# A change to a kernel

A Trainium2 kernel in raw Bass. Each change is traced through the code before it is run; then its result is given, and at the end why.

## The inputs

The reference program's inputs, by name, type and shape:

~~~text
x: float32 [64, 128, 256]
adj: float32 [128, 128]
L0_gnn_Wq: float32 [256, 256]
L0_gnn_Wk: float32 [256, 256]
L0_gnn_Wv: float32 [256, 256]
L1_gnn_w_qkv: float32 [256, 768]
L1_gnn_w_proj: float32 [256, 256]
L1_gnn_b_proj: float32 [256]
L1_gnn_ln_gamma: float32 [256]
L1_gnn_ln_beta: float32 [256]
~~~

## The kernel

This version passes the check below.

~~~python
import concourse.bass as bass
from concourse import mybir
from contextlib import ExitStack
def gnn_two_layer_kernel(nc, x, adj, wq0, wk0, wv0, w_qkv, w_proj, b_proj, gamma, beta, out):
    fp32 = mybir.dt.float32
    f32r = mybir.dt.float32r
    ALU = mybir.AluOpType
    ACT = mybir.ActivationFunctionType
    BATCH, N, D = x.shape
    H = 8
    HD = D // H
    S = 2
    C = D // 128
    R = 128 // HD
    J = S * C
    PAIRS = BATCH // S
    HALF = C * S * N // 2
    EPS = 1e-5
    SCALE = float(HD) ** -0.5
    MASKED = 1e30
    LOOP_FROM, LOOP_TO = 6, PAIRS - 2
    x_pairs = x.rearrange("(p s) n d -> p n s d", s=S)
    out_pairs = out.rearrange("(p s) n d -> p n s d", s=S)
    ctx = ExitStack()
    with ctx:
        def sb(name, shape, dt=fp32):
            return ctx.enter_context(nc.sbuf_tensor(name, shape, dt))
        def sem(name):
            return ctx.enter_context(nc.semaphore(name))
        wq0_sb = sb("wq0_sb", [128, C, D])
        wk0_sb = sb("wk0_sb", [128, C, D])
        wv0_sb = sb("wv0_sb", [128, C, D])
        wqkv_sb = sb("wqkv_sb", [128, C, 3 * D])
        wproj_sb = sb("wproj_sb", [128, C, D])
        adj_sb = sb("adj_sb", [N, N])
        bias_bc = sb("bias_bc", [128, D])
        bias2 = sb("bias2", [128, S, D])
        gamma_bc = sb("gamma_bc", [128, D])
        beta_bc = sb("beta_bc", [128, D])
        beta2 = sb("beta2", [128, S, D])
        ident = sb("ident", [128, 128])
        mask_sb = sb("mask_sb", [N, N])
        eps_c = sb("eps_c", [128, S])
        mhalf_c = sb("mhalf_c", [128, S])
        m_hi = sb("m_hi", [128, C, D], f32r)
        m_lo = sb("m_lo", [128, C, D], f32r)
        wu_hi = sb("wu_hi", [128, C, S, D + N], f32r)
        wu_lo = sb("wu_lo", [128, C, S, D + N], f32r)
        wqk_hi = sb("wqk_hi", [128, C, 2 * D], f32r)
        wqk_lo = sb("wqk_lo", [128, C, 2 * D], f32r)
        wv1_hi = sb("wv1_hi", [128, C, D], f32r)
        wv1_lo = sb("wv1_lo", [128, C, D], f32r)
        wp_hi = sb("wp_hi", [128, C, D], f32r)
        wp_lo = sb("wp_lo", [128, C, D], f32r)
        x_sb = [sb(f"x_sb{b}", [N, S, D]) for b in range(2)]
        xT_hi = sb("xT_hi", [128, C, S, N], f32r)
        xT_lo = sb("xT_lo", [128, C, S, N], f32r)
        v0_sb = sb("v0_sb", [N, S, D])
        relm = sb("relm", [N, S, N])
        sq_junk = sb("sq_junk", [N, S, N])
        ssq = sb("ssq", [N, S])
        rnorm = sb("rnorm", [N, S])
        y0 = sb("y0", [N, S, D])
        st0 = sb("st0", [N, S, 6])
        mv0 = sb("mv0", [N, S, 2])
        ve0 = sb("ve0", [N, S])
        rstd0 = sb("rstd0", [N, S])
        x1 = [sb(f"x1_{b}", [N, S, D]) for b in range(2)]
        x1b = [sb(f"x1b_{b}", [N, S, D]) for b in range(2)]
        x1T_hi = sb("x1T_hi", [128, C, S, N], f32r)
        x1T_lo = sb("x1T_lo", [128, C, S, N], f32r)
        qT = sb("qT", [128, C, S, N])
        kT = sb("kT", [128, C, S, N])
        v1 = [sb(f"v1_{b}", [N, S, D]) for b in range(2)]
        nmax = sb("nmax", [N, R, J])
        rsum = sb("rsum", [N, R, J])
        rinv = sb("rinv", [N, R, J])
        prob = [sb(f"prob{b}", [N, R, J, N]) for b in range(2)]
        pT = sb("pT", [N, R, J, N])
        oT_hi = sb("oT_hi", [128, S, C, N], f32r)
        oT_lo = sb("oT_lo", [128, S, C, N], f32r)
        o_sb = sb("o_sb", [N, S, D])
        ores = sb("ores", [N, S, D])
        og = sb("og", [N, S, D])
        y1 = sb("y1", [N, S, D])
        st1 = sb("st1", [N, S, 6])
        mv1 = sb("mv1", [N, S, 2])
        ve1 = sb("ve1", [N, S])
        rstd1 = sb("rstd1", [N, S])
        st2 = sb("st2", [N, S, 6])
        mv2 = sb("mv2", [N, S, 2])
        ve2 = sb("ve2", [N, S])
        rstd2 = sb("rstd2", [N, S])
        x2 = [sb(f"x2_{b}", [N, S, D]) for b in range(2)]
        score = [ctx.enter_context(nc.psum_tensor(f"score{r}", [128, J, N], fp32)) for r in range(R)]
        work = [ctx.enter_context(nc.psum_tensor(f"work{b}", [128, 512], fp32)) for b in range(4)]
        vr_bank, rt_bank, o0_bank = [work[2], work[3]], work[1], work[2]
        xT_bank, pT_bank = work[3], [work[0], work[0], work[1], work[2]]
        u_bank, ot_bank, x1T_bank, pr_bank = work[0], work[1], work[2], work[3]
        q_bank, k_bank, v1_bank = work[0], work[1], work[3]
        weights_loaded = sem("weights_loaded")
        ident_zeroed = sem("ident_zeroed")
        ident_ready = sem("ident_ready")
        pool_consts = sem("pool_consts")
        m_made = sem("m_made")
        wvT_made = sem("wvT_made")
        setup_step = sem("setup_step")
        setup_done = sem("setup_done")
        x_loaded = [sem(f"x_loaded{b}") for b in range(2)]
        x2_stored = [sem(f"x2_stored{b}") for b in range(2)]
        xT_made = sem("xT_made")
        u_made = sem("u_made")
        vr_made = [sem(f"vr_made{s}") for s in range(S)]
        rel_made = sem("rel_made")
        o0_made = sem("o0_made")
        x1T_made = sem("x1T_made")
        q_made = sem("q_made")
        k_made = sem("k_made")
        v1_made = sem("v1_made")
        scores_made = sem("scores_made")
        pT_made = [sem(f"pT_made{r}") for r in range(R)]
        oT_made = sem("oT_made")
        pr_made = sem("pr_made")
        xT_hi_done = sem("xT_hi_done")
        u_hi_done = sem("u_hi_done")
        v0_done = [sem(f"v0_done{s}") for s in range(S)]
        ssq_done = sem("ssq_done")
        x1T_hi_done = sem("x1T_hi_done")
        q_done = sem("q_done")
        k_done = sem("k_done")
        v1_done = sem("v1_done")
        exp_done = [sem(f"exp_done{r}") for r in range(R)]
        pT_done = [sem(f"pT_done{r}") for r in range(R)]
        oT_hi_done = sem("oT_hi_done")
        xT_lo_done = sem("xT_lo_done")
        u_lo_done = sem("u_lo_done")
        relm_done = [sem(f"relm_done{s}") for s in range(S)]
        y0_done = sem("y0_done")
        st0_done = sem("st0_done")
        mv0_done = sem("mv0_done")
        x1_done = sem("x1_done")
        x1T_lo_done = sem("x1T_lo_done")
        max_done = [sem(f"max_done{r}") for r in range(R)]
        rinv_done = [sem(f"rinv_done{r}") for r in range(R)]
        oT_lo_done = sem("oT_lo_done")
        o_done = sem("o_done")
        st1_done = sem("st1_done")
        mv1_done = sem("mv1_done")
        og_done = sem("og_done")
        y1_done = sem("y1_done")
        st2_done = sem("st2_done")
        mv2_done = sem("mv2_done")
        x2_done = sem("x2_done")
        rnorm_done = sem("rnorm_done")
        ve0_done = sem("ve0_done")
        rstd0_done = sem("rstd0_done")
        x1b_done = sem("x1b_done")
        prob_done = [sem(f"prob_done{r}") for r in range(R)]
        ores_done = sem("ores_done")
        ve1_done = sem("ve1_done")
        rstd1_done = sem("rstd1_done")
        ve2_done = sem("ve2_done")
        rstd2_done = sem("rstd2_done")
        def wait(eng, semaphore, count):
            if not (isinstance(count, int) and count <= 0):
                eng.wait_ge(semaphore, count)
        def counts(eng, t):
            kept = {}
            def count(c):
                if isinstance(t, int):
                    return min(t + c, PAIRS)
                if c not in kept:
                    kept[c] = eng.snap(t + c)
                return kept[c]
            return count
        def dma_count(eng, t, c, b):
            if isinstance(t, int):
                return 8 * (t + c - b) + 16
            return eng.snap(8 * t + (8 * (c - b) + 16))
        def run_steps(eng, step):
            for t in range(LOOP_FROM):
                step(t, t % 2)
            with eng.Fori(LOOP_FROM, LOOP_TO - 1, 2) as t:
                step(t, 0)
                step(t + 1, 1)
            for t in range(LOOP_TO, PAIRS + 3):
                step(t, t % 2)
        def present(t, c):
            return not isinstance(t, int) or 0 <= t + c < PAIRS
        block = ctx.enter_context(nc.Block())
        @block.sync
        def _(sp):
            for dst, src in ((adj_sb, adj),
                             (wq0_sb, wq0.rearrange("(c p) n -> p c n", p=128)),
                             (wk0_sb, wk0.rearrange("(c p) n -> p c n", p=128)),
                             (wv0_sb, wv0.rearrange("(c p) n -> p c n", p=128)),
                             (wqkv_sb, w_qkv.rearrange("(c p) n -> p c n", p=128)),
                             (wproj_sb, w_proj.rearrange("(c p) n -> p c n", p=128)),
                             (bias_bc, b_proj.rearrange("(a n) -> a n", a=1).to_broadcast([128, D])),
                             (gamma_bc, gamma.rearrange("(a n) -> a n", a=1).to_broadcast([128, D])),
                             (beta_bc, beta.rearrange("(a n) -> a n", a=1).to_broadcast([128, D]))):
                sp.dma_start(dst[:], src).then_inc(weights_loaded, 16)
            for b in range(2):
                sp.dma_start(x_sb[b][:], x_pairs[b]).then_inc(x_loaded[b], 16)
            def step(t, b):
                count = counts(sp, t)
                if present(t, 2):
                    wait(sp, y0_done, count(1))
                    sp.dma_start(x_sb[b][:], x_pairs[t + 2]).then_inc(x_loaded[b], 16)
                if present(t, -3):
                    wait(sp, x2_done, count(-2))
                    sp.dma_start(out_pairs[t - 3], x2[1 - b][:]).then_inc(x2_stored[1 - b], 16)
            run_steps(sp, step)
            for b in range(2):
                sp.wait_ge(x2_stored[b], 16 * PAIRS // 2)
        @block.gpsimd
        def _(pool):
            nc.gpsimd.memset(ident[:], 0.0).then_inc(ident_zeroed, 1)
            nc.gpsimd.memset(eps_c[:], EPS).then_inc(pool_consts, 1)
            nc.gpsimd.memset(mhalf_c[:], -0.5).then_inc(pool_consts, 1)
            pool.wait_ge(ident_zeroed, 1)
            nc.gpsimd.affine_select(out=ident[:], in_=ident[:], compare_op=ALU.not_equal, fill=1.0, base=0,
                                    pattern=[[-1, 128]], channel_multiplier=1).then_inc(ident_ready, 1)
            pool.wait_ge(pool_consts, 2)
            pool.wait_ge(setup_done, 1)
            def inv_sqrt(mv, ve, ve_done, rstd, rstd_done, mv_ready, value):
                wait(pool, mv_ready, value)
                nc.gpsimd.tensor_tensor(ve[:], mv[:, :, 1], eps_c[:], ALU.add).then_inc(ve_done, 1)
                wait(pool, ve_done, value)
                nc.gpsimd.tensor_tensor(rstd[:], ve[:], mhalf_c[:], ALU.pow).then_inc(rstd_done, 1)
            def step(t, b):
                count = counts(pool, t)
                A, B, CC = present(t, 0), present(t, -1), present(t, -2)
                def normalise(r):
                    wait(pool, rinv_done[r], count(0))
                    nc.gpsimd.tensor_tensor(prob[1 - b][:, r], prob[1 - b][:, r],
                                            rinv[:, r].unsqueeze(2).to_broadcast([N, J, N]),
                                            ALU.mult).then_inc(prob_done[r], 1)
                if B:
                    wait(pool, x1_done, count(0))
                    wait(pool, ores_done, count(-2))
                    nc.gpsimd.tensor_tensor(x1b[1 - b][:], x1[1 - b][:], beta2[:], ALU.add).then_inc(x1b_done, 1)
                if A:
                    wait(pool, ssq_done, count(1))
                    nc.gpsimd.tensor_tensor(rnorm[:], ssq[:], mhalf_c[:], ALU.pow).then_inc(rnorm_done, 1)
                if B:
                    normalise(0)
                if A:
                    inv_sqrt(mv0, ve0, ve0_done, rstd0, rstd0_done, mv0_done, count(1))
                if B:
                    normalise(1)
                    normalise(2)
                if CC:
                    wait(pool, o_done, count(-1))
                    nc.gpsimd.tensor_tensor(ores[:], o_sb[:], x1b[b][:], ALU.add).then_inc(ores_done, 1)
                    inv_sqrt(mv1, ve1, ve1_done, rstd1, rstd1_done, mv1_done, count(-1))
                if B:
                    normalise(3)
                if CC:
                    inv_sqrt(mv2, ve2, ve2_done, rstd2, rstd2_done, mv2_done, count(-1))
            run_steps(pool, step)
        @block.scalar
        def _(act):
            act.wait_ge(setup_done, 1)
            def copy_xT(count):
                wait(act, xT_made, count(2))
                nc.scalar.copy(xT_hi[:].rearrange("p c s n -> p (c s n)"), xT_bank[:]).then_inc(xT_hi_done, 1)
            def copy_u(count):
                wait(act, u_made, count(2))
                nc.scalar.copy(wu_hi[:, :, :, D:D + N],
                               u_bank[:].rearrange("p (c s n) -> p c s n", c=C, s=S)).then_inc(u_hi_done, 1)
            def step(t, b):
                count = counts(act, t)
                A, B, CC, NEXT = present(t, 0), present(t, -1), present(t, -2), present(t, 1)
                def copy_v0(s):
                    wait(act, relm_done[s], count(1))
                    wait(act, o0_made, count(0))
                    nc.scalar.copy(v0_sb[:, s], vr_bank[s][:, 0:D]).then_inc(v0_done[s], 1)
                def copy_pT(r):
                    wait(act, pT_made[r], count(-1))
                    wait(act, oT_made, count(-2))
                    nc.scalar.copy(pT[:, r].rearrange("p j n -> p (j n)"), pT_bank[r][:]).then_inc(pT_done[r], 1)
                def exps(r):
                    wait(act, max_done[r], count(0))
                    wait(act, pT_made[r], count(-2))
                    for j in range(J):
                        last = nc.scalar.activation(prob[1 - b][:, r, j], score[r][:, j], ACT.Exp,
                                                    bias=nmax[:, r, j:j + 1], scale=-1.0,
                                                    accum_out=rsum[:, r, j:j + 1])
                    last.then_inc(exp_done[r], 1)
                if B:
                    wait(act, v1_made, count(0))
                    wait(act, oT_made, count(-2))
                    nc.scalar.copy(v1[1 - b][:].rearrange("p s n -> p (s n)"), v1_bank[:]).then_inc(v1_done, 1)
                if A:
                    copy_v0(0)
                    copy_v0(1)
                    wait(act, rel_made, count(1))
                    for s in range(S):
                        last = nc.scalar.activation(sq_junk[:, s], rt_bank[:, s * N:(s + 1) * N], ACT.Square,
                                                    accum_out=ssq[:, s:s + 1])
                    last.then_inc(ssq_done, 1)
                if CC:
                    copy_pT(0)
                if B:
                    exps(0)
                if NEXT:
                    copy_xT(count)
                if CC:
                    copy_pT(1)
                    copy_pT(2)
                    copy_pT(3)
                if B:
                    exps(1)
                if NEXT:
                    copy_u(count)
                if CC:
                    wait(act, oT_made, count(-1))
                    wait(act, pr_made, count(-2))
                    nc.scalar.copy(oT_hi[:].rearrange("p s c n -> p (s c n)"), ot_bank[:]).then_inc(oT_hi_done, 1)
                if A:
                    wait(act, x1T_made, count(1))
                    nc.scalar.copy(x1T_hi[:].rearrange("p c s n -> p (c s n)"), x1T_bank[:]).then_inc(x1T_hi_done, 1)
                if B:
                    exps(2)
                    exps(3)
                if A:
                    wait(act, q_made, count(1))
                    nc.scalar.copy(qT[:].rearrange("p c s n -> p (c s n)"), q_bank[:]).then_inc(q_done, 1)
                    wait(act, k_made, count(1))
                    nc.scalar.copy(kT[:].rearrange("p c s n -> p (c s n)"), k_bank[:]).then_inc(k_done, 1)
            copy_xT(lambda c: 1)
            copy_u(lambda c: 1)
            run_steps(act, step)
        @block.vector
        def _(dve):
            steps = [0]
            def in_turn(instruction):
                steps[0] += 1
                instruction.then_inc(setup_step, 1)
                dve.wait_ge(setup_step, steps[0])
            def split(hi, lo, full):
                in_turn(nc.vector.tensor_copy(hi, full))
                in_turn(nc.vector.tensor_tensor(lo, full, hi.bitcast(fp32), ALU.subtract))
            dve.wait_ge(weights_loaded, 9 * 16)
            dve.wait_ge(ident_ready, 1)
            nc.vector.tensor_scalar(mask_sb[:], adj_sb[:], 0.0, MASKED, ALU.is_equal, ALU.mult)
            nc.vector.tensor_copy(bias2[:], bias_bc[:].unsqueeze(1).to_broadcast([128, S, D]))
            nc.vector.tensor_copy(beta2[:], beta_bc[:].unsqueeze(1).to_broadcast([128, S, D]))
            in_turn(nc.vector.tensor_scalar(wqkv_sb[:, :, 0:D], wqkv_sb[:, :, 0:D], -SCALE, None, ALU.mult))
            split(wqk_hi[:], wqk_lo[:], wqkv_sb[:, :, 0:2 * D])
            split(wv1_hi[:], wv1_lo[:], wqkv_sb[:, :, 2 * D:3 * D])
            split(wp_hi[:], wp_lo[:], wproj_sb[:])
            dve.wait_ge(m_made, 1)
            split(m_hi[:], m_lo[:], work[0][:].rearrange("p (c n) -> p c n", c=C))
            dve.wait_ge(wvT_made, 1)
            for s in range(S):
                split(wu_hi[:, :, s, 0:D], wu_lo[:, :, s, 0:D], work[1][:].rearrange("p (c n) -> p c n", c=C))
            nc.vector.memset(st0[:], 0.0).then_inc(setup_done, 1)
            def split_xT(value):
                wait(dve, xT_hi_done, value)
                nc.vector.tensor_tensor(xT_lo[:].rearrange("p c s n -> p (c s n)"), xT_bank[:],
                                        xT_hi[:].bitcast(fp32).rearrange("p c s n -> p (c s n)"),
                                        ALU.subtract).then_inc(xT_lo_done, 1)
            def split_u(value):
                wait(dve, u_hi_done, value)
                nc.vector.tensor_tensor(wu_lo[:, :, :, D:D + N],
                                        u_bank[:].rearrange("p (c s n) -> p c s n", c=C, s=S),
                                        wu_hi[:, :, :, D:D + N].bitcast(fp32), ALU.subtract).then_inc(u_lo_done, 1)
            split_xT(1)
            split_u(1)
            def step(t, b):
                count = counts(dve, t)
                def norm_stats(y, st, mv, st_done, mv_done, value):
                    for s in range(S):
                        last = nc.vector.bn_stats(st[:, s], y[:, s])
                    last.then_inc(st_done, 1)
                    dve.wait_ge(setup_done, 1)
                    wait(dve, st_done, value)
                    for s in range(S):
                        last = nc.vector.bn_aggr(mv[:, s], st[:, s])
                    last.then_inc(mv_done, 1)
                def maxes(r):
                    dve.wait_ge(setup_done, 1)
                    if r == 0:
                        wait(dve, scores_made, count(0))
                    wait(dve, exp_done[r], count(-1))
                    for j in range(J):
                        last = nc.vector.tensor_tensor_reduce(out=score[r][:, j], in0=score[r][:, j], in1=mask_sb[:],
                                                              scale=1.0, scalar=3e38, op0=ALU.add, op1=ALU.min,
                                                              accum_out=nmax[:, r, j:j + 1])
                    last.then_inc(max_done[r], 1)
                def inverses(r):
                    wait(dve, exp_done[r], count(0))
                    wait(dve, prob_done[r], count(-1))
                    nc.vector.reciprocal(rinv[:, r], rsum[:, r]).then_inc(rinv_done[r], 1)
                def mask_rel(s):
                    wait(dve, vr_made[s], count(1))
                    nc.vector.tensor_tensor(relm[:, s], vr_bank[s][:, D:D + N], adj_sb[:],
                                            ALU.mult).then_inc(relm_done[s], 1)
                A, B, CC, NEXT = present(t, 0), present(t, -1), present(t, -2), present(t, 1)
                if A:
                    mask_rel(0)
                if present(t, -3):
                    wait(dve, rstd2_done, count(-2))
                    wait(dve, x2_stored[1 - b], dma_count(dve, t, -5, 1 - b))
                    for s in range(S):
                        last = nc.vector.tensor_scalar(x2[1 - b][:, s], y1[:, s], mv2[:, s, 0:1], rstd2[:, s:s + 1],
                                                       ALU.subtract, ALU.mult)
                    last.then_inc(x2_done, 1)
                if B:
                    maxes(0)
                if A:
                    mask_rel(1)
                if B:
                    maxes(1)
                if A:
                    wait(dve, o0_made, count(1))
                    wait(dve, rnorm_done, count(1))
                    for s in range(S):
                        last = nc.vector.scalar_tensor_tensor(y0[:, s], o0_bank[:, s * D:(s + 1) * D], rnorm[:, s:s + 1],
                                                              x_sb[b][:, s], ALU.mult, ALU.add)
                    last.then_inc(y0_done, 1)
                    wait(dve, y0_done, count(1))
                    norm_stats(y0, st0, mv0, st0_done, mv0_done, count(1))
                if B:
                    inverses(0)
                    maxes(2)
                if NEXT:
                    split_xT(count(2))
                if B:
                    maxes(3)
                if A:
                    wait(dve, rstd0_done, count(1))
                    wait(dve, x1b_done, count(-1))
                    for s in range(S):
                        last = nc.vector.tensor_scalar(x1[b][:, s], y0[:, s], mv0[:, s, 0:1], rstd0[:, s:s + 1],
                                                       ALU.subtract, ALU.mult)
                    last.then_inc(x1_done, 1)
                if NEXT:
                    split_u(count(2))
                if B:
                    inverses(1)
                if CC:
                    wait(dve, oT_hi_done, count(-1))
                    nc.vector.tensor_tensor(oT_lo[:].rearrange("p s c n -> p (s c n)"), ot_bank[:],
                                            oT_hi[:].bitcast(fp32).rearrange("p s c n -> p (s c n)"),
                                            ALU.subtract).then_inc(oT_lo_done, 1)
                if A:
                    wait(dve, x1T_hi_done, count(1))
                    nc.vector.tensor_tensor(x1T_lo[:].rearrange("p c s n -> p (c s n)"), x1T_bank[:],
                                            x1T_hi[:].bitcast(fp32).rearrange("p c s n -> p (c s n)"),
                                            ALU.subtract).then_inc(x1T_lo_done, 1)
                if CC:
                    wait(dve, pr_made, count(-1))
                    wait(dve, ores_done, count(-2))
                    nc.vector.tensor_tensor(o_sb[:].rearrange("p s n -> p (s n)"), pr_bank[:],
                                            bias2[:].rearrange("p s n -> p (s n)"), ALU.add).then_inc(o_done, 1)
                if B:
                    inverses(2)
                if CC:
                    wait(dve, o_done, count(-1))
                    norm_stats(o_sb, st1, mv1, st1_done, mv1_done, count(-1))
                    wait(dve, mv1_done, count(-1))
                    for s in range(S):
                        last = nc.vector.scalar_tensor_tensor(og[:, s], o_sb[:, s], mv1[:, s, 0:1], gamma_bc[:],
                                                              ALU.subtract, ALU.mult)
                    last.then_inc(og_done, 1)
                if B:
                    inverses(3)
                if CC:
                    wait(dve, og_done, count(-1))
                    wait(dve, rstd1_done, count(-1))
                    wait(dve, ores_done, count(-1))
                    for s in range(S):
                        last = nc.vector.scalar_tensor_tensor(y1[:, s], og[:, s], rstd1[:, s:s + 1], ores[:, s],
                                                              ALU.mult, ALU.add)
                    last.then_inc(y1_done, 1)
                    wait(dve, y1_done, count(-1))
                    norm_stats(y1, st2, mv2, st2_done, mv2_done, count(-1))
            run_steps(dve, step)
        @block.tensor
        def _(pe):
            pe.wait_ge(weights_loaded, 9 * 16)
            pe.wait_ge(ident_ready, 1)
            for a in range(C):
                for e in range(C):
                    last = nc.tensor.matmul(work[0][:, a * D:(a + 1) * D], wq0_sb[:, e, a * 128:(a + 1) * 128],
                                            wk0_sb[:, e, :], start=(e == 0), stop=(e == C - 1))
            last.then_inc(m_made, 1)
            for c in range(C):
                for e in range(C):
                    last = nc.tensor.transpose(work[1][:, c * D + e * 128:c * D + (e + 1) * 128],
                                               wv0_sb[:, e, c * 128:(c + 1) * 128], ident[:])
            last.then_inc(wvT_made, 1)
            pe.wait_ge(setup_done, 1)
            def matmul_split(bank, passes, before_last=None):
                for n, (l, r) in enumerate(passes):
                    if n == 2 and before_last is not None:
                        before_last()
                    for c in range(C):
                        last = nc.tensor.matmul(bank, l(c), r(c), start=(n == 0 and c == 0),
                                                stop=(n == 2 and c == C - 1))
                return last
            def weights_times(bank, w_hi, w_lo, at, a_hi, a_lo, before_last=None):
                def weights(w):
                    return lambda c: w[:, c, at:at + 128]
                def tokens(a):
                    return lambda c: a[:, c].rearrange("p s n -> p (s n)")
                return matmul_split(bank, [(weights(w_hi), tokens(a_hi)), (weights(w_lo), tokens(a_hi)),
                                           (weights(w_hi), tokens(a_lo))], before_last)
            def transpose_x(src, bank, made):
                for c in range(C):
                    for s in range(S):
                        last = nc.tensor.transpose(bank[:, (c * S + s) * N:(c * S + s + 1) * N],
                                                   src[:, s, c * 128:(c + 1) * 128], ident[:])
                last.then_inc(made, 1)
            def project_u(count):
                wait(pe, xT_hi_done, count(2))
                for u in range(C):
                    last = weights_times(u_bank[:, u * S * N:(u + 1) * S * N], m_hi, m_lo, u * 128, xT_hi, xT_lo,
                                         lambda: wait(pe, xT_lo_done, count(2)) if u == 0 else None)
                last.then_inc(u_made, 1)
            pe.wait_ge(x_loaded[0], 16)
            transpose_x(x_sb[0], xT_bank, xT_made)
            project_u(lambda c: c - 1)
            def step(t, b):
                count = counts(pe, t)
                def scores(s, c):
                    j = s * C + c
                    for r in range(R):
                        last = nc.tensor.matmul(score[r][:, j], qT[HD * r:HD * (r + 1), c, s, :],
                                                kT[HD * r:HD * (r + 1), c, s, :], start=True, stop=True)
                    return last
                def transpose_probs(r):
                    wait(pe, prob_done[r], count(-1))
                    for j in range(J):
                        last = nc.tensor.transpose(pT_bank[r][:, j * N:(j + 1) * N], prob[b][:, r, j], ident[:])
                    last.then_inc(pT_made[r], 1)
                def values1(s):
                    if s == 0:
                        wait(pe, o_done, count(-2))
                        wait(pe, x1T_lo_done, count(0))
                    last = matmul_split(v1_bank[:, s * D:(s + 1) * D],
                                        [(lambda c: x1T_hi[:, c, s], lambda c: wv1_hi[:, c]),
                                         (lambda c: x1T_hi[:, c, s], lambda c: wv1_lo[:, c]),
                                         (lambda c: x1T_lo[:, c, s], lambda c: wv1_hi[:, c])])
                    if s == S - 1:
                        last.then_inc(v1_made, 1)
                def values_rel(s):
                    if s == 0:
                        wait(pe, u_hi_done, count(1))
                    else:
                        wait(pe, v1_done, count(0))
                    last = matmul_split(vr_bank[s][:, 0:D + N],
                                        [(lambda c: xT_hi[:, c, s], lambda c: wu_hi[:, c, s]),
                                         (lambda c: xT_lo[:, c, s], lambda c: wu_hi[:, c, s]),
                                         (lambda c: xT_hi[:, c, s], lambda c: wu_lo[:, c, s])],
                                        lambda: wait(pe, u_lo_done, count(1)) if s == 0 else None)
                    last.then_inc(vr_made[s], 1)
                A, B, CC, NEXT = present(t, 0), present(t, -1), present(t, -2), present(t, 1)
                if B:
                    values1(0)
                if A:
                    values_rel(0)
                if B:
                    for r in range(R):
                        wait(pe, exp_done[r], count(-1))
                    wait(pe, q_done, count(0))
                    wait(pe, k_done, count(0))
                    scores(0, 0)
                    scores(0, 1)
                    values1(1)
                    scores(1, 0)
                    scores(1, 1).then_inc(scores_made, 1)
                if A:
                    values_rel(1)
                if CC:
                    transpose_probs(0)
                if A:
                    for s in range(S):
                        wait(pe, relm_done[s], count(1))
                        last = nc.tensor.transpose(rt_bank[:, s * N:(s + 1) * N], relm[:, s], ident[:])
                    last.then_inc(rel_made, 1)
                    for s in range(S):
                        wait(pe, v0_done[s], count(1))
                        last = nc.tensor.matmul(o0_bank[:, s * D:(s + 1) * D], relm[:, s], v0_sb[:, s],
                                                start=True, stop=True)
                    last.then_inc(o0_made, 1)
                if NEXT:
                    wait(pe, x_loaded[1 - b], dma_count(pe, t, 1, 1 - b))
                    transpose_x(x_sb[1 - b], xT_bank, xT_made)
                if CC:
                    wait(pe, pT_done[0], count(-1))
                    transpose_probs(1)
                    wait(pe, ssq_done, count(1))
                    transpose_probs(2)
                    wait(pe, y0_done, count(1))
                    transpose_probs(3)
                if NEXT:
                    if CC:
                        wait(pe, pT_done[1], count(-1))
                    project_u(count)
                if CC:
                    for r in range(R):
                        wait(pe, pT_done[r], count(-1))
                    for s in range(S):
                        for c in range(C):
                            j = s * C + c
                            for r in range(R):
                                h = c * R + r
                                last = nc.tensor.matmul(ot_bank[HD * r:HD * (r + 1), j * N:(j + 1) * N],
                                                        v1[b][:, s, h * HD:(h + 1) * HD], pT[:, r, j],
                                                        start=True, stop=True)
                    last.then_inc(oT_made, 1)
                if A:
                    wait(pe, x1_done, count(1))
                    transpose_x(x1[b], x1T_bank, x1T_made)
                if CC:
                    wait(pe, oT_hi_done, count(-1))
                    wait(pe, xT_lo_done, count(2))
                    if not A:
                        wait(pe, v1_done, count(0))
                        wait(pe, o_done, count(-2))
                    for s in range(S):
                        last = matmul_split(pr_bank[:, s * D:(s + 1) * D],
                                            [(lambda c: oT_hi[:, s, c], lambda c: wp_hi[:, c]),
                                             (lambda c: oT_hi[:, s, c], lambda c: wp_lo[:, c]),
                                             (lambda c: oT_lo[:, s, c], lambda c: wp_hi[:, c])],
                                            lambda: wait(pe, oT_lo_done, count(-1)) if s == 0 else None)
                    last.then_inc(pr_made, 1)
                if A:
                    wait(pe, x1T_hi_done, count(1))
                    for part, bank, made in ((0, q_bank, q_made), (1, k_bank, k_made)):
                        if part == 0:
                            wait(pe, u_lo_done, count(2))
                        else:
                            wait(pe, oT_lo_done, count(-1))
                        for u in range(C):
                            last = weights_times(bank[:, u * S * N:(u + 1) * S * N], wqk_hi, wqk_lo,
                                                 part * D + u * 128, x1T_hi, x1T_lo,
                                                 lambda: wait(pe, x1T_lo_done, count(1)) if part + u == 0 else None)
                        last.then_inc(made, 1)
            run_steps(pe, step)
_INS = ['x', 'adj', 'L0_gnn_Wq', 'L0_gnn_Wk', 'L0_gnn_Wv', 'L1_gnn_w_qkv', 'L1_gnn_w_proj',
        'L1_gnn_b_proj', 'L1_gnn_ln_gamma', 'L1_gnn_ln_beta']
_OUTS = [((64, 128, 256), 'float32')]
def kernel(**inputs):
    import numpy as _np
    import concourse.bacc as _bacc
    from concourse import mybir as _mybir
    from concourse.bass_utils import run_bass_kernel_spmd as _run
    nc = _bacc.Bacc("TRN2", target_bir_lowering=False, num_devices=1)
    arrays, args = {}, []
    for name in _INS:
        a = _np.ascontiguousarray(inputs[name])
        arrays[f"in_{name}_dram"] = a
        args.append(nc.dram_tensor(f"in_{name}_dram", a.shape, _mybir.dt.from_np(a.dtype), kind="ExternalInput").ap())
    for i, (shape, dtype) in enumerate(_OUTS):
        dt = _mybir.dt.from_np(_np.dtype(dtype))
        args.append(nc.dram_tensor(f"out_{i}_dram", shape, dt, kind="ExternalOutput").ap())
    gnn_two_layer_kernel(nc, *args)
    r = _run(nc, [arrays], core_ids=[0])
    got = tuple(r.results[0][f"out_{i}_dram"] for i in range(len(_OUTS)))
    return got[0]
~~~

## The check

Each version is built for the chip and then run in the instruction-level simulator with its race detector on. The run must end, and the outputs must be finite and agree with the reference within bounds. A version can fail by a data race, a semaphore race, a deadlock, NaN or inf, wrong values, a read of memory that it has not written, or a refusal by the build. The simulator fills memory that was never written with NaN and refuses most reads of bytes that still belong to an earlier tile.

## Change 1, to the kernel above

~~~diff
--- before.py
+++ after.py
@@ -94,10 +94,10 @@
         x2 = [sb(f"x2_{b}", [N, S, D]) for b in range(2)]
         score = [ctx.enter_context(nc.psum_tensor(f"score{r}", [128, J, N], fp32)) for r in range(R)]
         work = [ctx.enter_context(nc.psum_tensor(f"work{b}", [128, 512], fp32)) for b in range(4)]
-        vr_bank, rt_bank, o0_bank = [work[2], work[3]], work[1], work[2]
-        xT_bank, pT_bank = work[3], [work[0], work[0], work[1], work[2]]
-        u_bank, ot_bank, x1T_bank, pr_bank = work[0], work[1], work[2], work[3]
-        q_bank, k_bank, v1_bank = work[0], work[1], work[3]
+        vr_bank, v1_bank, rt_bank = [work[0], work[1]], work[2], work[3]
+        o0_bank, xT_bank, pT_bank = work[0], work[1], [work[2], work[3], work[0], work[1]]
+        u_bank, ot_bank, x1T_bank, pr_bank = work[2], work[3], work[0], work[1]
+        q_bank, k_bank = work[2], work[3]
         weights_loaded = sem("weights_loaded")
         ident_zeroed = sem("ident_zeroed")
         ident_ready = sem("ident_ready")
@@ -231,11 +231,15 @@
             def step(t, b):
                 count = counts(pool, t)
                 A, B, CC = present(t, 0), present(t, -1), present(t, -2)
-                def normalise(r):
-                    wait(pool, rinv_done[r], count(0))
-                    nc.gpsimd.tensor_tensor(prob[1 - b][:, r], prob[1 - b][:, r],
-                                            rinv[:, r].unsqueeze(2).to_broadcast([N, J, N]),
+                def normalise(r, c):
+                    p = prob[(1 - b) if c == 0 else b]
+                    wait(pool, rinv_done[r], count(c))
+                    nc.gpsimd.tensor_tensor(p[:, r], p[:, r], rinv[:, r].unsqueeze(2).to_broadcast([N, J, N]),
                                             ALU.mult).then_inc(prob_done[r], 1)
+                if CC:
+                    normalise(R - 1, -1)
+                if present(t, -3):
+                    inv_sqrt(mv2, ve2, ve2_done, rstd2, rstd2_done, mv2_done, count(-2))
                 if B:
                     wait(pool, x1_done, count(0))
                     wait(pool, ores_done, count(-2))
@@ -243,21 +247,16 @@
                 if A:
                     wait(pool, ssq_done, count(1))
                     nc.gpsimd.tensor_tensor(rnorm[:], ssq[:], mhalf_c[:], ALU.pow).then_inc(rnorm_done, 1)
-                if B:
-                    normalise(0)
-                if A:
                     inv_sqrt(mv0, ve0, ve0_done, rstd0, rstd0_done, mv0_done, count(1))
                 if B:
-                    normalise(1)
-                    normalise(2)
+                    normalise(0, 0)
+                    normalise(1, 0)
                 if CC:
                     wait(pool, o_done, count(-1))
                     nc.gpsimd.tensor_tensor(ores[:], o_sb[:], x1b[b][:], ALU.add).then_inc(ores_done, 1)
                     inv_sqrt(mv1, ve1, ve1_done, rstd1, rstd1_done, mv1_done, count(-1))
                 if B:
-                    normalise(3)
-                if CC:
-                    inv_sqrt(mv2, ve2, ve2_done, rstd2, rstd2_done, mv2_done, count(-1))
+                    normalise(2, 0)
             run_steps(pool, step)
         @block.scalar
         def _(act):
@@ -288,30 +287,26 @@
                                                     bias=nmax[:, r, j:j + 1], scale=-1.0,
                                                     accum_out=rsum[:, r, j:j + 1])
                     last.then_inc(exp_done[r], 1)
+                if A:
+                    copy_v0(0)
+                    copy_v0(1)
                 if B:
                     wait(act, v1_made, count(0))
                     wait(act, oT_made, count(-2))
                     nc.scalar.copy(v1[1 - b][:].rearrange("p s n -> p (s n)"), v1_bank[:]).then_inc(v1_done, 1)
                 if A:
-                    copy_v0(0)
-                    copy_v0(1)
                     wait(act, rel_made, count(1))
                     for s in range(S):
                         last = nc.scalar.activation(sq_junk[:, s], rt_bank[:, s * N:(s + 1) * N], ACT.Square,
                                                     accum_out=ssq[:, s:s + 1])
                     last.then_inc(ssq_done, 1)
-                if CC:
-                    copy_pT(0)
-                if B:
-                    exps(0)
                 if NEXT:
                     copy_xT(count)
                 if CC:
-                    copy_pT(1)
-                    copy_pT(2)
-                    copy_pT(3)
-                if B:
-                    exps(1)
+                    for r in range(R):
+                        copy_pT(r)
+                if B:
+                    exps(0)
                 if NEXT:
                     copy_u(count)
                 if CC:
@@ -322,11 +317,14 @@
                     wait(act, x1T_made, count(1))
                     nc.scalar.copy(x1T_hi[:].rearrange("p c s n -> p (c s n)"), x1T_bank[:]).then_inc(x1T_hi_done, 1)
                 if B:
+                    exps(1)
                     exps(2)
-                    exps(3)
                 if A:
                     wait(act, q_made, count(1))
                     nc.scalar.copy(qT[:].rearrange("p c s n -> p (c s n)"), q_bank[:]).then_inc(q_done, 1)
+                if B:
+                    exps(3)
+                if A:
                     wait(act, k_made, count(1))
                     nc.scalar.copy(kT[:].rearrange("p c s n -> p (c s n)"), k_bank[:]).then_inc(k_done, 1)
             copy_xT(lambda c: 1)
@@ -384,24 +382,37 @@
                     dve.wait_ge(setup_done, 1)
                     if r == 0:
                         wait(dve, scores_made, count(0))
-                    wait(dve, exp_done[r], count(-1))
                     for j in range(J):
                         last = nc.vector.tensor_tensor_reduce(out=score[r][:, j], in0=score[r][:, j], in1=mask_sb[:],
                                                               scale=1.0, scalar=3e38, op0=ALU.add, op1=ALU.min,
                                                               accum_out=nmax[:, r, j:j + 1])
                     last.then_inc(max_done[r], 1)
-                def inverses(r):
-                    wait(dve, exp_done[r], count(0))
-                    wait(dve, prob_done[r], count(-1))
+                def inverses(r, c):
+                    wait(dve, exp_done[r], count(c))
+                    wait(dve, prob_done[r], count(c - 1))
                     nc.vector.reciprocal(rinv[:, r], rsum[:, r]).then_inc(rinv_done[r], 1)
                 def mask_rel(s):
                     wait(dve, vr_made[s], count(1))
                     nc.vector.tensor_tensor(relm[:, s], vr_bank[s][:, D:D + N], adj_sb[:],
                                             ALU.mult).then_inc(relm_done[s], 1)
                 A, B, CC, NEXT = present(t, 0), present(t, -1), present(t, -2), present(t, 1)
+                LAST = present(t, -3)
                 if A:
                     mask_rel(0)
-                if present(t, -3):
+                    mask_rel(1)
+                if CC:
+                    inverses(R - 1, -1)
+                if LAST:
+                    wait(dve, og_done, count(-2))
+                    wait(dve, rstd1_done, count(-2))
+                    wait(dve, ores_done, count(-2))
+                    for s in range(S):
+                        last = nc.vector.scalar_tensor_tensor(y1[:, s], og[:, s], rstd1[:, s:s + 1], ores[:, s],
+                                                              ALU.mult, ALU.add)
+                    last.then_inc(y1_done, 1)
+                    wait(dve, y1_done, count(-2))
+                    norm_stats(y1, st2, mv2, st2_done, mv2_done, count(-2))
+                if LAST:
                     wait(dve, rstd2_done, count(-2))
                     wait(dve, x2_stored[1 - b], dma_count(dve, t, -5, 1 - b))
                     for s in range(S):
@@ -411,25 +422,19 @@
                 if B:
                     maxes(0)
                 if A:
-                    mask_rel(1)
-                if B:
-                    maxes(1)
-                if A:
                     wait(dve, o0_made, count(1))
                     wait(dve, rnorm_done, count(1))
                     for s in range(S):
                         last = nc.vector.scalar_tensor_tensor(y0[:, s], o0_bank[:, s * D:(s + 1) * D], rnorm[:, s:s + 1],
                                                               x_sb[b][:, s], ALU.mult, ALU.add)
                     last.then_inc(y0_done, 1)
+                if NEXT:
+                    split_xT(count(2))
+                if A:
                     wait(dve, y0_done, count(1))
                     norm_stats(y0, st0, mv0, st0_done, mv0_done, count(1))
                 if B:
-                    inverses(0)
-                    maxes(2)
-                if NEXT:
-                    split_xT(count(2))
-                if B:
-                    maxes(3)
+                    maxes(1)
                 if A:
                     wait(dve, rstd0_done, count(1))
                     wait(dve, x1b_done, count(-1))
@@ -437,10 +442,9 @@
                         last = nc.vector.tensor_scalar(x1[b][:, s], y0[:, s], mv0[:, s, 0:1], rstd0[:, s:s + 1],
                                                        ALU.subtract, ALU.mult)
                     last.then_inc(x1_done, 1)
-                if NEXT:
-                    split_u(count(2))
-                if B:
-                    inverses(1)
+                if B:
+                    inverses(0, 0)
+                    maxes(2)
                 if CC:
                     wait(dve, oT_hi_done, count(-1))
                     nc.vector.tensor_tensor(oT_lo[:].rearrange("p s c n -> p (s c n)"), ot_bank[:],
@@ -451,14 +455,15 @@
                     nc.vector.tensor_tensor(x1T_lo[:].rearrange("p c s n -> p (c s n)"), x1T_bank[:],
                                             x1T_hi[:].bitcast(fp32).rearrange("p c s n -> p (c s n)"),
                                             ALU.subtract).then_inc(x1T_lo_done, 1)
+                if NEXT:
+                    split_u(count(2))
+                if B:
+                    maxes(3)
                 if CC:
                     wait(dve, pr_made, count(-1))
                     wait(dve, ores_done, count(-2))
                     nc.vector.tensor_tensor(o_sb[:].rearrange("p s n -> p (s n)"), pr_bank[:],
                                             bias2[:].rearrange("p s n -> p (s n)"), ALU.add).then_inc(o_done, 1)
-                if B:
-                    inverses(2)
-                if CC:
                     wait(dve, o_done, count(-1))
                     norm_stats(o_sb, st1, mv1, st1_done, mv1_done, count(-1))
                     wait(dve, mv1_done, count(-1))
@@ -467,17 +472,8 @@
                                                               ALU.subtract, ALU.mult)
                     last.then_inc(og_done, 1)
                 if B:
-                    inverses(3)
-                if CC:
-                    wait(dve, og_done, count(-1))
-                    wait(dve, rstd1_done, count(-1))
-                    wait(dve, ores_done, count(-1))
-                    for s in range(S):
-                        last = nc.vector.scalar_tensor_tensor(y1[:, s], og[:, s], rstd1[:, s:s + 1], ores[:, s],
-                                                              ALU.mult, ALU.add)
-                    last.then_inc(y1_done, 1)
-                    wait(dve, y1_done, count(-1))
-                    norm_stats(y1, st2, mv2, st2_done, mv2_done, count(-1))
+                    inverses(1, 0)
+                    inverses(2, 0)
             run_steps(dve, step)
         @block.tensor
         def _(pe):
@@ -538,9 +534,6 @@
                         last = nc.tensor.transpose(pT_bank[r][:, j * N:(j + 1) * N], prob[b][:, r, j], ident[:])
                     last.then_inc(pT_made[r], 1)
                 def values1(s):
-                    if s == 0:
-                        wait(pe, o_done, count(-2))
-                        wait(pe, x1T_lo_done, count(0))
                     last = matmul_split(v1_bank[:, s * D:(s + 1) * D],
                                         [(lambda c: x1T_hi[:, c, s], lambda c: wv1_hi[:, c]),
                                          (lambda c: x1T_hi[:, c, s], lambda c: wv1_lo[:, c]),
@@ -551,7 +544,7 @@
                     if s == 0:
                         wait(pe, u_hi_done, count(1))
                     else:
-                        wait(pe, v1_done, count(0))
+                        wait(pe, o_done, count(-2))
                     last = matmul_split(vr_bank[s][:, 0:D + N],
                                         [(lambda c: xT_hi[:, c, s], lambda c: wu_hi[:, c, s]),
                                          (lambda c: xT_lo[:, c, s], lambda c: wu_hi[:, c, s]),
@@ -559,10 +552,9 @@
                                         lambda: wait(pe, u_lo_done, count(1)) if s == 0 else None)
                     last.then_inc(vr_made[s], 1)
                 A, B, CC, NEXT = present(t, 0), present(t, -1), present(t, -2), present(t, 1)
-                if B:
-                    values1(0)
                 if A:
                     values_rel(0)
+                    values_rel(1)
                 if B:
                     for r in range(R):
                         wait(pe, exp_done[r], count(-1))
@@ -570,18 +562,17 @@
                     wait(pe, k_done, count(0))
                     scores(0, 0)
                     scores(0, 1)
+                    values1(0)
                     values1(1)
-                    scores(1, 0)
-                    scores(1, 1).then_inc(scores_made, 1)
-                if A:
-                    values_rel(1)
-                if CC:
-                    transpose_probs(0)
                 if A:
                     for s in range(S):
                         wait(pe, relm_done[s], count(1))
                         last = nc.tensor.transpose(rt_bank[:, s * N:(s + 1) * N], relm[:, s], ident[:])
                     last.then_inc(rel_made, 1)
+                if B:
+                    scores(1, 0)
+                    scores(1, 1).then_inc(scores_made, 1)
+                if A:
                     for s in range(S):
                         wait(pe, v0_done[s], count(1))
                         last = nc.tensor.matmul(o0_bank[:, s * D:(s + 1) * D], relm[:, s], v0_sb[:, s],
@@ -591,15 +582,21 @@
                     wait(pe, x_loaded[1 - b], dma_count(pe, t, 1, 1 - b))
                     transpose_x(x_sb[1 - b], xT_bank, xT_made)
                 if CC:
-                    wait(pe, pT_done[0], count(-1))
+                    wait(pe, v1_done, count(0))
+                    transpose_probs(0)
+                    wait(pe, ssq_done, count(1))
                     transpose_probs(1)
-                    wait(pe, ssq_done, count(1))
+                    wait(pe, y0_done, count(1))
                     transpose_probs(2)
-                    wait(pe, y0_done, count(1))
+                    wait(pe, xT_lo_done, count(2))
+                    if not A:
+                        wait(pe, o_done, count(-2))
                     transpose_probs(3)
                 if NEXT:
                     if CC:
-                        wait(pe, pT_done[1], count(-1))
+                        wait(pe, pT_done[0], count(-1))
+                    elif B:
+                        wait(pe, v1_done, count(0))
                     project_u(count)
                 if CC:
                     for r in range(R):
@@ -618,10 +615,6 @@
                     transpose_x(x1[b], x1T_bank, x1T_made)
                 if CC:
                     wait(pe, oT_hi_done, count(-1))
-                    wait(pe, xT_lo_done, count(2))
-                    if not A:
-                        wait(pe, v1_done, count(0))
-                        wait(pe, o_done, count(-2))
                     for s in range(S):
                         last = matmul_split(pr_bank[:, s * D:(s + 1) * D],
                                             [(lambda c: oT_hi[:, s, c], lambda c: wp_hi[:, c]),
~~~

### Trace

1. Hunks in order.
 - Banks: vr = work0, work1; v1 = work2; rt = work3; o0 = work0; xT = work1; pT = work2, 3, 0, 1; u = work2; ot = work3; x1T = work0; pr = work1; q = work2; k = work3.
 - Pool: `normalise(r, c)`; r=3 moves one step later (`p = prob[b]`); the mv2 `inv_sqrt` moves under `present(t, -3)` with `count(-2)`.
 - Scalar: `copy_v0` goes before the v1 copy; `exps` are spread out, `exps(3)` between the q and k copies.
 - Vector: `maxes` loses its `exp_done` wait; `inverses(3, -1)` and the y1 block move into the next step; `split_xT` is earlier, `split_u` later.
 - Tensor: `values1` loses its `o_done` and `x1T_lo_done` waits; `values_rel(1)` waits `o_done`; scores and transposes are reordered; the pr waits go.

2. Bank use in a full step t, in PE order: vr0 (w0), vr1 (w1), scores(0), v1 (w2), rt (w3), scores(1), o0 (w0), xT (w1), pT0 (w2), pT1 (w3), pT2 (w0), pT3 (w1), u (w2), ot (w3), x1T (w0), pr (w1), q (w2), k (w3). Each bank's readers must be done before its next writer.

3. w0. x1T(t-1) is read by the x1T_hi copy and the DVE x1T_lo. vr0(t) waits `u_hi_done count(1)`; scalar `copy_u` comes before x1T_hi in the step, so this alone does not cover them. At step t-1, however, PE waited `x1T_hi_done` ahead of q and `x1T_lo_done` in q's `before_last` (part+u == 0). Both readers are closed before vr0(t). vr0's readers are mask_rel(0) and copy_v0(0): rt waits `relm_done[0]`; o0 s=0 waits `v0_done[0]`, which copies from w0. The o0 s=1 write also lands in w0, after that wait. o0's reader is y0: pT2 waits `y0_done, count(1)`. pT2's reader is copy_pT(2): PE waits all `pT_done` before ot, hence before x1T. Without CC (t=0,1), x1T waits `x1_done`, which follows y0. w0 closes.

4. w1. pr(t-1), pair t-3, is read by o_sb, incrementing `o_done` to t-2 in that step. vr1(t) waits `o_done, count(-2)` = t-2. At t=3, pr in step 2 is pair 0 and the wait is for 1. vr1's readers: copy_v0(1) gives v0_done[1], waited before o0 s=1, before xT; mask_rel(1) was waited before rt. xT's readers: xT_hi copy and split_xT, which itself waits `xT_hi_done`. pT3 waits `xT_lo_done, count(2)`, capped at PAIRS. For t=PAIRS-1, NEXT is false; vr1's readers are covered, value 64/2=32. For t=0,1 with no CC, vr1(t+1) at step t+1 must follow split_xT(t+2): project_u's `before_last` waits `xT_lo_done`. pT3 then copy_pT(3), waited before ot, before pr. In the drain, t=32 and 33, not A: PE waits `o_done, count(-2)`, t=32: 30, the previous step's pr being pair 29, o_done 30. It closes; count(-2) at t=33 is 31, pair 30, right.

5. w2. q(t-1) is read by the qT copy; v1(t) comes after `q_done, count(0)`. v1's reader gives `v1_done, count(0)`: pT0 waits it; for t=1, `elif B` waits it before u. At t=0, v1 is absent and u(1) follows the prologue u(0), whose readers are `u_hi_done` (vr0) and `u_lo_done` (vr0's before_last). pT0's reader: project_u waits `pT_done[0], count(-1)`. u's readers: q waits `u_lo_done, count(2)`; split_u itself waits u_hi. At t=31, NEXT is false, and q follows pT0, whose pT_done was waited. At t=32, B, CC: v1(32) after `q_done` 32; pT0 after v1_done. Closed.

6. w3. k(t-1) is read by the kT copy; rt comes after scores(0), which waited `k_done, count(0)`. At t=0, no predecessor. At t=33 pT1 follows ot/pT of step 32: ot's readers oT_hi and oT_lo. rt's reader: `ssq_done, count(1)` before pT1. pT1 before ot: all pT_done waited. ot before k: `oT_lo_done, count(-1)` waited. At t=1, count(-1) is 0, skipped; k(1) follows rt(1), read before ssq → rnorm → y0 → x1, and `x1_done` is waited. At t=33 pT1 after ot: pr's `before_last` waited oT_lo of the earlier step. Setup uses of work0 and work1 precede setup_done.

7. Score banks. Scores(t) waits `exp_done[r], count(-1)` on PE, and maxes is behind `scores_made`, so the removed exp wait is implied for nmax overwrite (exp(t-1) read nmax) as well: exp_done(t-1) → PE → scores_made → maxes. But scores(0) runs on PE before scores(1) and maxes waits scores_made at the end. That closes the data hazard; the race detector follows such chains.

8. Is `exps(r)` overwriting prob safe? It writes `prob[1-b]`, last read by the transposes of pair t-3 in step t-1 and waited by `pT_made[r], count(-2)`. rsum[r]: exps(r) at t overwrites rsum, read by inverses(r) of the previous pair. Who orders that? In exps, beside `max_done[r], count(0)`, there is `pT_made count(-2)` = t-2, pair t-3 transposed. The previous pair is t-2. For r = 0, 1, 2: inverses(r, 0) at t-1 precedes this step's maxes(r) on DVE, and `max_done[r], count(0)` is waited; inverses(3, -1) at t also precedes maxes(3). In the old code, rsum had the same path: inverses(r) then maxes(r) on the same queue. The gap for r=2: inverses(2) last in step t-1, maxes(2) late in step t; DVE is strict FIFO. Closer still, PE's scores do not wait on it, but exps(0) follows copy_pT(0), which needs prob_done[0] of pair t-2, hence rinv_done. The scalar queue executes all copy_pT(r) at step t before every exps, and copy_pT(3) needs pT_made[3] t-1, prob_done[3], rinv_done[3]. So rsum is ordered by semaphores.

9. Tensor v1 reads x1T_lo(t-1): waited in q's before_last with count(1) in step t-1. x1T_hi likewise. Overwrite of x1T_hi by the copy at t: `x1T_made` is behind v1 on PE. v1 sbuf `v1[1-b]`: waits `oT_made, count(-2)`, pair t-3. qT overwrite: q_made follows scores. oT_hi overwrite waits `pr_made`; oT_lo waits oT_hi. wu_hi overwrite by copy_u: u_made follows vr; wu_lo likewise.

10. Deadlock. DVE step t: mask_rel 0 and 1 need vr1, which needs o_done t-2, earlier in DVE step t-1. inverses(3,-1) needs exp_done[3] t-1, issued in act step t-1 between q and k. act needs `q_made` there, which needs u_lo_done (DVE split_u, after x1T_lo in step t-1); x1T_lo needs x1T_hi, act before exps(1). DVE maxes(3) comes after split_u; act exps(3) after the q copy. DVE split_u needs copy_u, on act after exps(0), needing maxes(0): earlier. DVE inverses(0,0) needs exps(0): fine. oT_lo needs oT_hi copy, after copy_u, after u_made, needing pT_done[0] and xT_lo. DVE maxes(2) precedes oT_lo; act exps(2) follows. DVE o_sb needs pr, needing oT_lo, and act's k copy is not required. exps(1) needs maxes(1), early. Then inverses(1), (2) at the end need exps(1), (2): fine.

11. Pool step t: normalise(3,-1) needs inverses(3,-1); mv2 needs DVE norm_stats at t. DVE rstd2 follows normalise(3) and mv2: fine. y1 needs `rstd1_done, count(-2)`, pool step t-1, and mv1, DVE t-1. x1b waits `x1_done, count(0)` and `ores_done, count(-2)`. rnorm needs ssq; normalise(0), (1) need inverses(0,0) and inverses(1,0). But inverses(1,0) is at the end of DVE step t, after o_sb and norm_stats(o_sb), og. Pool then does ores; DVE at step t waits only `ores_done, count(-2)`, t-2 of the previous pair, done in pool step t-1. No cycle. PE transposes at t: prob_done[3], count(-1), comes from pool's start of step t, needing DVE inverses(3,-1) early. DVE maxes(0) needs scores_made; PE scores(1) after rt needs mask_rel: fine. PE o0 needs copy_v0, act first. copy_v0 waits `o0_made, count(0)`: earlier.

12. Overwrites around y1: og written at t by pair t-2, after y1 of pair t-3 earlier on DVE with waits between. ores is overwritten by pool at t; y1 read it: o_done(t-1) follows y1_done on DVE. ve1/rstd1: rstd1 overwritten after `mv1_done`, which follows. mv1, o_sb: o_sb waits `ores_done count(-2)`; og reading o_sb at t-1 was completed by the `og_done` wait at t. mv2: bn_aggr at t overwrites mv2, read by x2 at t-1; y1 write at t also follows x2's read of y1, in-order, with og_done waits and many instructions between; WAR on the FIFO Vector queue, and `wait(dve, og_done...)` does not include x2_done. In the old code x2 also preceded y1 without an x2_done wait. RAW ones have semaphores. x2 reads mv2 after rstd2_done, which implies mv2_done. x2 buffer `x2[1-b]`, sp unchanged.

13. rinv[r] overwrite waits `prob_done[r], count(c-1)`: r=3, t-2, right. x1b[b] read at CC: buffer written in step t-1 at `x1b[1-b]`, same. x1b write over pair t-3's waits ores t-2. x1[b] waits x1b_done t-1, where pool's x1b at step t is before rnorm: fine. x1[b] also read by PE x1T at t-2, on which x1T_hi depends. relm overwrite at t: mask_rel(1) moved up; relm read by o0(t-1), `o0_made` → DVE y0 at t-1. relm was also read by rt. v0_sb waits o0_made. y0 read by x1(t-1) before overwrite: x1_done → PE → later. st0/norm chain unaffected.

14. Ends. t=34: LAST, pair 31: y1 waits og_done 32, rstd1_done 32; pool `present(34,-3)` mv2 count 32. t=2: CC without LAST, normalise(3,-1) on prob[0]; pair 0 written in step 1 as prob[1-1]=prob[0]. Right. t=33: inverses(3,-1), count(-1)=32. t=3 wait values: mv2_done 1, right. Loop is t=6..29; no clipped phase inside.

15. Forecast: the riskiest new access is vr1 writing work1 beside the late o_sb read, closed by `wait(pe, o_done, count(-2))`, with the drain closed by the same wait under `if not A`. rsum is closed through pT_made and normalise. No cycle, no unwritten read and no new operand type appears; a pass is expected.

Verdict before the run: it passes the check (chance of passing: 84 in 100).

### Result

The version passed the check.

## Why change 1 passed

A near version failed with a data race:

~~~text
RaceCondition: Single-core race (core 0)
READ(og) without proper synchronization with prior op WRITE(og) which is DVE instruction #135, but this READ is only synchronized with DVE instructions through #134.
Prior Instruction I-1224 : DVE TensorScalarPtr wait:S[mv1_done]>=1 out=[dt.float32@og_set:[[512, 128], [1, 256]]] in=[dt.float32@o_sb_set:[[512, 128], [1, 256]], dt.float32@mv1_set:[[4, 128], [1, 1]], dt.float32@gamma_bc_set:[[256, 128], [1, 256]]] op0=AluOpType.subtract reverse0=False op1=AluOpType.mult reverse1=False apply_transpose=False is_tensor_scalar_addr=False is_scalar_tensor_tensor=True is_tensor_tensor_scan=False negate_second_output=False 
[cut]
~~~

From that version to this one (the hunks that bear on the fault; 7 others are left out):

~~~diff
--- before.py
+++ after.py
@@ -405,4 +404,5 @@
                     inverses(R - 1, -1)
                 if LAST:
+                    wait(dve, og_done, count(-2))
                     wait(dve, rstd1_done, count(-2))
                     wait(dve, ores_done, count(-2))
~~~

The easiest place to break is the moved y1 block. `y1` for pair t-3 now runs a step after `og` was written, on the same Vector queue, and reads `og`. Of its three waits, `rstd1_done` follows from `mv1_done`, which is posted before `og` is issued, and `ores_done` follows from `o_done`, earlier still. For the last pair, at t=34, neither proves that the `og` write finished; only `wait(dve, og_done, count(-2))` does, and `last.then_inc(og_done, 1)` sits on the later of the two `og` instructions.

The near version moved the block without that line. Its message names a READ of `og` ordered only through DVE #134 while the writer is #135, which waits on `mv1_done`. #134 is likely the last `bn_aggr`, whose completion `rstd1_done` carries. Intervening Vector work did not count as order for the detector.

The old kernel had `wait(dve, og_done, count(-1))` in the same block. The deciding rule comes from the message: queue order on DVE does not order a read after a write. The Trainium skill's VectorE page agrees that the DRAIN does not make a same-engine read-after-write safe, but it measured consecutive ops and found that one intervening op removes the stale read. The chip behaviour of the near version, with other ops between, is not run.

The trace in hindsight. The forecast was right. Step 12 came closest, but it closed the deciding read only with "RAW ones have semaphores"; it used the `og_done` wait for the `o_sb` overwrite and never showed that `rstd1_done` and `ores_done` can fall short of `og`. Step 15 named the `vr1` write as the riskiest access instead. The bank walk in steps 3 to 6, the drain counts 30 and 31 and the cycle check in steps 10 and 11 agree with the code and with the pass. The pass settles, for the checker, step 12's doubt on `y1` and `mv2` being rewritten after x2 reads them without an `x2_done` wait. The code answers it too: the `og` of step t-1 follows that x2 on DVE, so the `og_done` wait at t, which the checker counts as order through that instruction, reaches past x2's reads.

To carry over. When a Vector block moves to a later step, check for each tensor it reads whether a kept wait is posted after that tensor's last write; waits on sibling results such as `rstd1_done` and `ores_done` can stop short of that write.
